# Ordering of the PSUM bank that the attention output transposes, projections and normaliser share, in a raw-Bass transformer-layer kernel

A Trainium2 kernel in raw Bass, reviewed for correctness before it was run.

## The reference

~~~python
import numpy as np
import jax
import jax.numpy as jnp
def _softmax(x, axis=-1):
    return jax.nn.softmax(x, axis=axis)
def _gelu(x):
    return jax.nn.gelu(x, approximate=True)
def _silu(x):
    return jax.nn.silu(x)
def _sigmoid(x):
    return jax.nn.sigmoid(x)
def _layernorm(x, axis=-1, eps=1e-05):
    m = jnp.mean(x, axis=axis, keepdims=True)
    v = jnp.var(x, axis=axis, keepdims=True)
    return (x - m) / jnp.sqrt(v + eps)
def _scatter_add(tgt, idx, src, axis=0):
    return tgt.at[idx].add(src)
def _segment_sum(src, seg, n):
    return jax.ops.segment_sum(src, seg, n)
kernel_name = 'mk_hybrid_d1_jaxref_r8_fb163c'
def setup_inputs(seed: int=0):
    np.random.seed(seed)
    _w = jnp.asarray
    def _L0_attn_a_setup():
        import math
        import jax, jax.numpy as jnp
        import numpy as np
        B, S, D, H = (2, 256, 128, 16)
        HD = D // H
        key = jax.random.key(seed)
        k1, k2, k3 = jax.random.split(key, 3)
        h = jax.random.normal(k1, (B, S, D), dtype=jnp.float32)
        Wqvk = jax.random.normal(k2, (D, 3 * D), dtype=jnp.float32) * (1.0 / math.sqrt(D))
        Wo = jax.random.normal(k3, (D, D), dtype=jnp.float32) * (1.0 / math.sqrt(D))
        return {'h': h, 'Wqvk': Wqvk, 'Wo': Wo}
    _L0_attn_a_in = _L0_attn_a_setup()
    def _L0_attn_b_setup():
        import jax, jax.numpy as jnp
        import numpy as np
        D_MODEL = 128
        N_HEADS = 16
        D_LATENT = 32
        HEAD_DIM = D_MODEL // N_HEADS
        def apply_rope(x):
            B, T, H, D = x.shape
            inv_freq = 1.0 / 10000.0 ** (jnp.arange(0, D, 2, dtype=jnp.float32) / D)
            t = jnp.arange(T, dtype=jnp.float32)
            freqs = t[:, None] * inv_freq[None, :]
            sin_f = jnp.sin(freqs)[None, :, None, :]
            cos_f = jnp.cos(freqs)[None, :, None, :]
            x1, x2 = jnp.split(x, 2, axis=-1)
            return jnp.concatenate([x1 * cos_f - x2 * sin_f, x1 * sin_f + x2 * cos_f], axis=-1)
        key = jax.random.key(seed)
        ks = jax.random.split(key, 10)
        B, T = (4, 512)
        s = lambda fan_in: 1.0 / np.sqrt(fan_in)
        return {'x': jax.random.normal(ks[0], (B, T, D_MODEL), dtype=jnp.float32), 'Wq': jax.random.normal(ks[1], (D_MODEL, D_MODEL), dtype=jnp.float32) * s(D_MODEL), 'bq': jnp.zeros((D_MODEL,), jnp.float32), 'Wdown': jax.random.normal(ks[2], (D_MODEL, D_LATENT), dtype=jnp.float32) * s(D_MODEL), 'bdown': jnp.zeros((D_LATENT,), jnp.float32), 'Wup': jax.random.normal(ks[3], (D_LATENT, 2 * D_MODEL), dtype=jnp.float32) * s(D_LATENT), 'bup': jnp.zeros((2 * D_MODEL,), jnp.float32), 'Wout': jax.random.normal(ks[4], (D_MODEL, D_MODEL), dtype=jnp.float32) * s(D_MODEL), 'bout': jnp.zeros((D_MODEL,), jnp.float32)}
    _L0_attn_b_in = _L0_attn_b_setup()
    def _L0_ffn_setup():
        import jax, jax.numpy as jnp
        import numpy as np
        from jax import lax
        D_MODEL = 128
        D_FF = 512
        NUM_EXPERTS = 24
        TOP_K = 2
        key = jax.random.key(seed)
        ks = jax.random.split(key, 7)
        s1 = 1.0 / np.sqrt(D_MODEL)
        s2 = 1.0 / np.sqrt(D_FF)
        x = jax.random.normal(ks[0], (2, 128, D_MODEL), dtype=jnp.float32)
        gate_w = jax.random.uniform(ks[1], (D_MODEL, NUM_EXPERTS), jnp.float32, -s1, s1)
        gate_b = jax.random.uniform(ks[2], (NUM_EXPERTS,), jnp.float32, -s1, s1)
        w1 = jax.random.uniform(ks[3], (NUM_EXPERTS, D_MODEL, D_FF), jnp.float32, -s1, s1)
        b1 = jax.random.uniform(ks[4], (NUM_EXPERTS, D_FF), jnp.float32, -s1, s1)
        w2 = jax.random.uniform(ks[5], (NUM_EXPERTS, D_FF, D_MODEL), jnp.float32, -s2, s2)
        b2 = jax.random.uniform(ks[6], (NUM_EXPERTS, D_MODEL), jnp.float32, -s2, s2)
        return {'x': x, 'gate_w': gate_w, 'gate_b': gate_b, 'w1': w1, 'b1': b1, 'w2': w2, 'b2': b2}
    _L0_ffn_in = _L0_ffn_setup()
    _d = {'L0_attn_a_h': _L0_attn_a_in['h'], 'L0_attn_a_Wqvk': _L0_attn_a_in['Wqvk'], 'L0_attn_a_Wo': _L0_attn_a_in['Wo'], 'L0_attn_b_Wq': _L0_attn_b_in['Wq'], 'L0_attn_b_bq': _L0_attn_b_in['bq'], 'L0_attn_b_Wdown': _L0_attn_b_in['Wdown'], 'L0_attn_b_bdown': _L0_attn_b_in['bdown'], 'L0_attn_b_Wup': _L0_attn_b_in['Wup'], 'L0_attn_b_bup': _L0_attn_b_in['bup'], 'L0_attn_b_Wout': _L0_attn_b_in['Wout'], 'L0_attn_b_bout': _L0_attn_b_in['bout'], 'L0_ffn_gate_w': _L0_ffn_in['gate_w'], 'L0_ffn_gate_b': _L0_ffn_in['gate_b'], 'L0_ffn_w1': _L0_ffn_in['w1'], 'L0_ffn_b1': _L0_ffn_in['b1'], 'L0_ffn_w2': _L0_ffn_in['w2'], 'L0_ffn_b2': _L0_ffn_in['b2']}
    _x0 = _d['L0_attn_a_h']
    _d['L0_attn_a_h'] = jax.random.normal(jax.random.fold_in(jax.random.key(seed), 1), (8, 512, 128), dtype=_x0.dtype)
    del _x0
    return _d
def reference(L0_attn_a_h, L0_attn_a_Wqvk, L0_attn_a_Wo, L0_attn_b_Wq, L0_attn_b_bq, L0_attn_b_Wdown, L0_attn_b_bdown, L0_attn_b_Wup, L0_attn_b_bup, L0_attn_b_Wout, L0_attn_b_bout, L0_ffn_gate_w, L0_ffn_gate_b, L0_ffn_w1, L0_ffn_b1, L0_ffn_w2, L0_ffn_b2):
    def _L0_attn_a_ref(h, Wqvk, Wo):
        import math
        import jax, jax.numpy as jnp
        import numpy as np
        B, S, D, H = (2, 256, 128, 16)
        HD = D // H
        b, s, d = h.shape
        qvk = (h @ Wqvk).reshape(b, s, 3, H, HD)
        q, v, k = (qvk[:, :, 0], qvk[:, :, 1], qvk[:, :, 2])
        scores = jnp.einsum('bshi,bthi->bsth', q, k)
        mask = jnp.where(jnp.arange(s)[None, :] > jnp.arange(s)[:, None], jnp.float32(-jnp.inf), jnp.float32(0.0))
        scores = scores + mask[None, :, :, None]
        scores = scores / math.sqrt(d)
        weights = jax.nn.softmax(scores, axis=2)
        wv = jnp.einsum('bsth,bthi->bshi', weights, v).reshape(b, s, d)
        return wv @ Wo
    def _L0_attn_b_ref(x, Wq, bq, Wdown, bdown, Wup, bup, Wout, bout):
        import jax, jax.numpy as jnp
        import numpy as np
        D_MODEL = 128
        N_HEADS = 16
        D_LATENT = 32
        HEAD_DIM = D_MODEL // N_HEADS
        def apply_rope(x):
            B, T, H, D = x.shape
            inv_freq = 1.0 / 10000.0 ** (jnp.arange(0, D, 2, dtype=jnp.float32) / D)
            t = jnp.arange(T, dtype=jnp.float32)
            freqs = t[:, None] * inv_freq[None, :]
            sin_f = jnp.sin(freqs)[None, :, None, :]
            cos_f = jnp.cos(freqs)[None, :, None, :]
            x1, x2 = jnp.split(x, 2, axis=-1)
            return jnp.concatenate([x1 * cos_f - x2 * sin_f, x1 * sin_f + x2 * cos_f], axis=-1)
        B, T, D = x.shape
        H, Dh = (N_HEADS, HEAD_DIM)
        q = x @ Wq + bq
        kv_latent = x @ Wdown + bdown
        kv = kv_latent @ Wup + bup
        q = q.reshape(B, T, H, Dh)
        kv = kv.reshape(B, T, H, 2 * Dh)
        k, v = jnp.split(kv, 2, axis=-1)
        q = apply_rope(q)
        k = apply_rope(k)
        att = jnp.einsum('bthd,btgd->bthg', q, k) / jnp.sqrt(jnp.float32(Dh))
        att = jax.nn.softmax(att, axis=-1)
        out = jnp.einsum('bthg,btgd->bthd', att, v)
        out = out.reshape(B, T, D)
        return out @ Wout + bout
    def _L0_ffn_ref(x, gate_w, gate_b, w1, b1, w2, b2):
        import jax, jax.numpy as jnp
        import numpy as np
        from jax import lax
        D_MODEL = 128
        D_FF = 512
        NUM_EXPERTS = 24
        TOP_K = 2
        gate_scores = jnp.einsum('bsd,de->bse', x, gate_w) + gate_b
        topk_val, topk_idx = lax.top_k(gate_scores, TOP_K)
        sparse_gates = jax.nn.softmax(topk_val, axis=-1)
        combine = jnp.sum(jax.nn.one_hot(topk_idx, NUM_EXPERTS, dtype=x.dtype) * sparse_gates[..., None], axis=-2)
        h = jax.nn.gelu(jnp.einsum('bsd,edf->besf', x, w1) + b1[None, :, None, :], approximate=False)
        y = jnp.einsum('besf,efd->besd', h, w2) + b2[None, :, None, :]
        out = jnp.einsum('bse,besd->bsd', combine, y)
        return out + x
    x = L0_attn_a_h
    x = x + _L0_attn_a_ref(_layernorm(x, axis=-1), L0_attn_a_Wqvk, L0_attn_a_Wo)
    x = x + _L0_ffn_ref(_layernorm(x, axis=-1), L0_ffn_gate_w, L0_ffn_gate_b, L0_ffn_w1, L0_ffn_b1, L0_ffn_w2, L0_ffn_b2)
    x = x + _L0_attn_b_ref(_layernorm(x, axis=-1), L0_attn_b_Wq, L0_attn_b_bq, L0_attn_b_Wdown, L0_attn_b_bdown, L0_attn_b_Wup, L0_attn_b_bup, L0_attn_b_Wout, L0_attn_b_bout)
    x = x + _L0_ffn_ref(_layernorm(x, axis=-1), L0_ffn_gate_w, L0_ffn_gate_b, L0_ffn_w1, L0_ffn_b1, L0_ffn_w2, L0_ffn_b2)
    return x
_drawn_inputs = setup_inputs
def setup_inputs(seed=0):
    import zlib
    import numpy as np
    out = dict(_drawn_inputs(seed))
    spreads = {'L0_attn_b_bq': (0.0, 0.47),
     'L0_attn_b_bdown': (0.0, 0.423),
     'L0_attn_b_bup': (0.0, 0.306),
     'L0_attn_b_bout': (0.0, 0.1)}
    factors = {'L0_ffn_b1': 5.13, 'L0_ffn_b2': 3.699}
    for name, (base, spread) in spreads.items():
        noise = np.random.default_rng([zlib.crc32(name.encode()), seed]).standard_normal(out[name].shape)
        drawn = base * np.exp(spread * noise) if base else spread * noise
        out[name] = jnp.asarray(drawn.astype(out[name].dtype))
    for name, factor in factors.items():
        out[name] = (out[name] * factor).astype(out[name].dtype)
    return out
~~~

## The kernel before

This version failed with a data race:

~~~text
PsumBankConflict: PSUM bank conflict (core 0): PE WRITE(bank5) and the earlier DVE READ(bank5) both use PSUM bank 5, partitions 0-31, and nothing orders them: the earlier instruction is DVE instruction #876 and engine PE is only synchronized with DVE instructions through #874. Two engines may not access one 2048-byte PSUM bank within the same 32-partition quadrant at the same time, reads included and whether or not their bytes overlap (here partitions 0-127 on DVE and 0-127 on PE): the bank is one single-ported RAM per partition and the hardware does not arbitrate. On trn2 the NEFF runs to completion and NRT reports TRAINIUM_NC_ERROR_TYPE_PSUM_COLLISION (NRT_EXEC_COMPLETED_WITH_ERR, code 1004), a colliding read can return corrupted data and a colliding Activation or DVE write is mostly dropped; measured for every pairing of a PE write, an Activation read or write and a DVE read or write in one block, clean across quadrants and across banks. Order the two with a semaphore wait, or put them on different banks. (neuron-cc's scheduler fences such pairs, in a pass concourse does not run; Tile serializes the accesses to each PSUM bank.)
Prior Instruction I-16954 : DVE TensorTensor wait:S[rs_done]>=31 out=[dt.float32@WV_set+64:[[512, 128], [128, 4], [1, 32]]] in=[dt.float32@bank5_set:[[512, 128], [32, 16], [1, 8]], dt.float32@RS_set:[[16, 128], [1, 16], [0, 8]]] op=AluOpType.mult  update:S[wv_done]++1
[cut]
~~~

Parts that the change does not touch are left out, as marked.

~~~python
from contextlib import ExitStack
import concourse.bass as bass
from concourse import mybir
F32 = mybir.dt.float32
BF16 = mybir.dt.bfloat16
I32 = mybir.dt.int32
ALU = mybir.AluOpType
ACT = mybir.ActivationFunctionType
AX = mybir.AxisListType
P = 128
D = 128
BATCH, SEQ = 8, 512
TILES = BATCH * SEQ // P
TPB = SEQ // P
H, HD = 16, 8
QUADS = H // 4
UNITS = BATCH * QUADS
STEPS = 10
LAG = 15
AHEAD = 6
SPLIT_AHEAD = 2
PT_SLOTS = 2 * STEPS
QS_RING, KT_RING, V_RING = 4, 4, 12
RING = 2 * TPB
EPS = 1e-5
NEG = -1e30
SLOTS = 6
HEADW = 64
HALF = 64
K48 = SLOTS * HD
LATENT = 32
NE, FF = 24, 512
FC = FF // P
GT = 4
TOKENS = TILES * P
REGION = TOKENS + P
DUMMY = NE * REGION
ROW_W = D + 2
STEP = 8
ROW_TILES = STEP * -(-((2 * TOKENS - NE) // P + NE) // STEP)
B2_EXPERTS = 6
SEND_LAG = 3
NOWHERE = 2 * 2 * TOKENS
def hybrid_layer(nc, h, Wqvk, Wo, gate_w, gate_b, w1, w2pack, b1, b2, Wq, bq, Wdown, bdown, Wup, bup, Wout, bout, rope, out):
    ctx = ExitStack()
    with ctx:
        def sb(name, shape, dt=F32):
            return ctx.enter_context(nc.sbuf_tensor(name, shape, dt))
        def ps(name, shape, dt=F32):
            return ctx.enter_context(nc.psum_tensor(name, shape, dt))
        def sem(name):
            return ctx.enter_context(nc.semaphore(name))
        X = sb("X", [P, TILES, D])
        NHALF = sb("NHALF", [P, GT])
        ONE = sb("ONE", [P, 1])
        IDF = sb("IDF", [P, P])
        IDB = sb("IDB", [P, P], BF16)
        LA = sb("LA", [P, 2, P], BF16)
        RA = sb("RA", [P, HALF], BF16)
        LB = sb("LB", [P, 2, P], BF16)
        RB = sb("RB", [P, HALF], BF16)
        WQ = sb("WQ", [D, 3 * D])
        WO = sb("WO", [D, D])
        XN = sb("XN", [P, D])
        XT = sb("XT", [D, P])
        QK = sb("QK", [P, 2, 2, QUADS, TPB, 4 * HD])
        R1 = sb("R1", [P, 2, D])
        QS = sb("QS", [P, QS_RING, 4 * TPB, HEADW], BF16)
        KS = sb("KS", [P, 2, 4 * TPB, HEADW], BF16)
        QT = sb("QT", [P, 2, 2, TPB, P], BF16)
        QT2 = sb("QT2", [P, 2, 2, TPB, P], BF16)
        KT = sb("KT", [P, KT_RING, 2, TPB, P], BF16)
        V = sb("V", [P, V_RING, H, HD + 1])
        PX = sb("PX", [P, 2, 4, 4])
        NM = sb("NM", [P, 2, TPB, 4])
        PT = sb("PT", [P, PT_SLOTS, SEQ])
        OS = sb("OS", [P, 2, SEQ])
        RS = sb("RS", [P, 4 * TPB])
        WV = sb("WV", [P, TPB, D])
        WVT = sb("WVT", [D, TPB, P])
        XG = sb("XG", [P, 2, GT, 2, ROW_W])
        XGT = sb("XGT", [D, GT, P])
# ... lines 83 to 85 left out
        XS = spent_wv[:, 0:2 * D].rearrange("p (a d) -> p a d", a=2)
        XST = spent_wv[:, 2 * D:4 * D].rearrange("p (a t) -> p a t", a=2)
        GW = sb("GW", [D, NE])
        GB = sb("GB", [P, NE])
        ONER = sb("ONER", [1, P])
        UT = sb("UT", [P, P], BF16)
        ONESB = sb("ONESB", [P, P], BF16)
        STAT = sb("STAT", [P, GT, 6])
        MEAN = sb("MEAN", [P, RING])
        VAR = sb("VAR", [P, RING])
        DIFF = sb("DIFF", [P, GT])
        RSD = sb("RSD", [P, RING])
        SHIFT = sb("SHIFT", [P, RING])
        STG = sb("STG", [P, GT, 6])
        MEG = sb("MEG", [P, GT])
        VAG = sb("VAG", [P, GT])
        DIG = sb("DIG", [P, GT])
        RSG = sb("RSG", [P, GT])
        SHG = sb("SHG", [P, GT])
        LG = sb("LG", [P, GT, NE])
        IOTA_E = sb("IOTA_E", [P, NE])
        IOTA_J = sb("IOTA_J", [ROW_TILES, 1])
        DEST = sb("DEST", [P, TILES, 2], I32)
        O1H = [sb(f"O1H{k}", [P, GT, NE]) for k in range(2)]
        CAND = sb("CAND", [P, GT, NE])
        MSK = sb("MSK", [P, GT, NE], BF16)
        TOP = sb("TOP", [P, 2, GT])
        TDIF = sb("TDIF", [P, GT])
        IDX = sb("IDX", [P, GT])
        EXPD = sb("EXPD", [P, GT])
        EXP1 = sb("EXP1", [P, GT])
        RUN0 = sb("RUN0", [P, NE])
        RUN = sb("RUN", [P, NE])
        POSF = sb("POSF", [P, GT, 2])
        POS = sb("POS", [P, 2, GT, 2], I32)
        CE = sb("CE", [ROW_TILES, NE])
        TI = sb("TI", [ROW_TILES, NE], I32)
        TF = sb("TF", [ROW_TILES, NE])
        TEND = sb("TEND", [ROW_TILES, NE])
        ONES_E = sb("ONES_E", [ROW_TILES, NE])
        CMP = sb("CMP", [ROW_TILES, NE])
        ERF = sb("ERF", [ROW_TILES, 2])
        EJ = sb("EJ", [1, ROW_TILES], I32)
        RJ = sb("RJ", [1, ROW_TILES], I32)
        PADR = sb("PADR", [1, NE], I32)
        PAD = sb("PAD", [P, ROW_W])
# ... lines 132 to 138 left out
        XI = sb("XI", [P, STEP, ROW_W])
        XI_I, XG_I, PAD_I = (x.bitcast(I32) for x in (XI[:, :, :], XG[:, :, :, :, :], PAD[:, :]))
        XIT = sb("XIT", [D, 2, P])
# ... lines 142 to 144 left out
        HT = QT[:, :, :, :, :].rearrange("p a g s t -> p (a g s t)").bitcast(F32).rearrange("p (a c t) -> p a c t", a=2, c=FC)
        WARM = sb("WARM", [P, 1])
        SETTLE = sb("SETTLE", [P, 2])
        Y = sb("Y", [P, 4, D])
        YC = in_keys.rearrange("p (a k t d) -> p a k t d", a=4, k=2, t=GT)
# ... lines 150 to 204 left out
        rows_in = nc.dram_tensor("rows_in", [(NE + 1) * REGION, ROW_W], F32, kind="Internal").ap()
        rows_out = nc.dram_tensor("rows_out", [2 * TOKENS, D], F32, kind="Internal").ap()
        rows_out_v = rows_out.rearrange("(k t p) d -> p k t d", p=P, k=2)
        GROUPS = TILES // GT
        R_LINKS = 15
        E_LINKS = 10
        B2_STEPS = 7
        BQ_W = sb("BQ_W", [D, D])
        BQ_B = sb("BQ_B", [1, D])
        BD_W = sb("BD_W", [D, LATENT])
        BD_B = sb("BD_B", [LATENT, 1])
        BU_W = sb("BU_W", [LATENT + 1, 2 * D])
        BO_W = sb("BO_W", [D, D])
        BO_B = sb("BO_B", [1, D])
        ROPE = sb("ROPE", [P, TPB, 2, HD])
        LT = sb("LT", [LATENT + 1, 2, P])
        QKR = in_keys[:, 0:4 * D].rearrange("p (a b h d) -> p a b h d", a=2, b=2, h=H)
        VB = spent_qk[:, 0:8 * D].rearrange("p (a h d) -> p a h d", a=8, h=H)
        T1 = spent_qk[:, 8 * D:12 * D].rearrange("p (a b h d) -> p a b h d", a=2, b=2, h=H)
        T2 = spent_o[:, 0:2 * D].rearrange("p (b h d) -> p b h d", b=2, h=H)
        ROT = in_keys[:, 8 * D:12 * D].rearrange("p (a b h d) -> p a b h d", a=2, b=2, h=H)
        PROD = weights[:, 8 * FF:16 * FF].rearrange("p (a h g d) -> p a h g d", a=2, h=H, g=H)
        ATT = spent_o[:, 2 * D:4 * D].rearrange("p (h g) -> p h g", h=H)
        AMX = sb("AMX", [P, H])
        SH = in_keys[:, 12 * D:16 * D].rearrange("p (a h g) -> p a h g", a=2, h=H)
        EX = spent_qk[:, 12 * D:16 * D].rearrange("p (a h g) -> p a h g", a=2, h=H)
        PROD2 = weights[:, 16 * FF:20 * FF].rearrange("p (g h d) -> p g h d", g=H, h=H)
        ASUM = sb("ASUM", [P, H])
        ARS = sb("ARS", [P, H])
        BWV = spent_o[:, 4 * D:6 * D].rearrange("p (a d) -> p a d", a=2)
        BWVT = spent_o[:, 6 * D:8 * D].rearrange("p (a t) -> p a t", a=2)
# ... lines 236 to 299 left out
        rs_done = sem("rs_done")
        wv_done = sem("wv_done")
        wvT_done = sem("wvT_done")
        wvT_copied = sem("wvT_copied")
# ... lines 304 to 317 left out
        STATS_J = {4: 0, 5: 1, 6: 2, 7: 3, 8: 4, 10: 5}
        NORM_J = {11: 0, 12: 1, 18: 2, 19: 3}
        NUMBERS_J, TURN_J, COPY_J, SECOND_J, LOGITS_J, EXP_J, RANKS_J = 15, 20, 21, 22, 28, 42, 48
        TOP_J = {30: 0, 31: 1, 34: 2, 35: 3, 36: 4, 37: 5, 38: 6, 40: 7, 41: 8, 44: 9, 45: 10, 46: 11}
        ROWS_J = {50: 0, 51: 1, 54: 2, 55: 3}
        LN_J = {2: 0, 4: 1, 5: 2, 6: 3, 8: 4, 10: 5}
# ... lines 324 to 862 left out
        def attb_dve(dve):
# ... lines 864 to 871 left out
            def slot(T, s, g):
# ... lines 873 to 879 left out
                V = (s - 1) % RING
# ... lines 881 to 953 left out
                sp.dma_start(W2[:, a:a + B2_EXPERTS, :],
                             w2pack[a:a + B2_EXPERTS, :, :].rearrange("e p n -> p e n")).then_inc(w2_in, 16)
            sp.dma_start(B1[:, :], b1).then_inc(w2_in, 16)
            attb_load(sp)
            for c in range(NE // B2_EXPERTS):
                if c > 0:
                    sp.wait_ge(b2_split, B2_STEPS * c)
                sp.dma_start(B2F[:, :], b2[:, c * B2_EXPERTS * D:(c + 1) * B2_EXPERTS * D].broadcast_to(
                    [96, B2_EXPERTS * D])).then_inc(b2_in, 16)
            experts_sp(sp, 0)
            experts_sp(sp, 1)
            sp.wait_ge(out_sent, 16 * GROUPS)
        def split_parts(pool, u):
            q, k = (QK[:, u // QUADS % 2, i, u % QUADS].rearrange("p t (h d) -> p (t h) d", d=HD) for i in range(2))
            qs, ks = (m[:, :, 0:K48].rearrange("p h (c d) -> p h c d", c=SLOTS) for m in (QS[:, u % QS_RING], KS[:, u % 2]))
            rq, rk = (R1[:, i, :].rearrange("p (h d) -> p h d", h=H) for i in range(2))
            def spread(x, n):
                return x.unsqueeze(2).broadcast_to([P, H, n, HD])
            def ones(n):
                return ONE[:, :].unsqueeze(2).unsqueeze(3).broadcast_to([P, H, n, HD])
            pool.wait_ge(qk_copied, TPB * (u // QUADS + 1))
            wait(pool, q2T_done, u - QS_RING + 1)
            wait(pool, kT_done, u - 1)
            pool.tensor_tensor(qs[:, :, 0:3, :], spread(q, 3), ones(3), ALU.mult).then_inc(hi_done, 1)
            pool.tensor_tensor(ks[:, :, 2:5, :], spread(k, 3), ones(3), ALU.mult).then_inc(hi_done, 1)
            pool.wait_ge(hi_done, 2 * u + 2)
            pool.tensor_tensor(rq, q, qs[:, :, 2, :], ALU.subtract).then_inc(r1_done, 1)
            pool.tensor_tensor(rk, k, ks[:, :, 2, :], ALU.subtract).then_inc(r1_done, 1)
            pool.wait_ge(r1_done, 2 * u + 2)
            pool.tensor_tensor(qs[:, :, 3:6:2, :], spread(rq, 2), ones(2), ALU.mult).then_inc(mid_done, 1)
            pool.tensor_tensor(ks[:, :, 0:6:5, :], spread(rk, 2), ones(2), ALU.mult).then_inc(mid_done, 1)
            pool.wait_ge(mid_done, 2 * u + 2)
            pool.tensor_tensor(qs[:, :, 4, :], rq, qs[:, :, 5, :], ALU.subtract).then_inc(parts_done, 1)
            pool.tensor_tensor(ks[:, :, 1, :], rk, ks[:, :, 5, :], ALU.subtract).then_inc(parts_done, 1)
        def normalize(pool, T):
            r = T % RING
            if T % GT == 0:
                pool.wait_ge(f_rstd, T // GT + 1)
            wait(pool, xT_done, T)
            pool.tensor_scalar(XN[:, :], row_at(X, T), MEAN[:, r:r + 1], RSD[:, r:r + 1], ALU.add,
                               ALU.mult).then_inc(xn_done, 1)
        @block.gpsimd
        def _(pool):
            pool.memset(NHALF[:, :], -0.5).then_inc(const_a, 1)
            pool.memset(ONE[:, :], 1.0).then_inc(const_a, 1)
            pool.memset(IDF[:, :], 0.0).then_inc(const_a, 1)
            pool.memset(IDB[:, :], 0.0).then_inc(const_a, 1)
            pool.memset(LA[:, :, :], 0.0).then_inc(const_a, 1)
            pool.memset(LB[:, :, :], 0.0).then_inc(const_a, 1)
            pool.memset(RA[:, :], 0.0).then_inc(const_a, 1)
            pool.memset(RB[:, :], 0.0).then_inc(const_a, 1)
            pool.memset(QS[:, :, :, :], 0.0).then_inc(const_a, 1)
            pool.memset(KS[:, :, :, 0:K48 + 2], 1.0).then_inc(const_a, 1)
            pool.memset(KS[:, :, :, K48 + 2:HEADW], 0.0).then_inc(const_a, 1)
            pool.wait_ge(const_a, 11)
            for m in (IDF, IDB):
                pool.affine_select(out=m[:, :], in_=m[:, :], compare_op=ALU.not_equal, fill=1.0, base=0,
                                   pattern=[[-1, P]], channel_multiplier=1).then_inc(const_ready, 1)
            count = [2]
            def mark(x, width, op, fill, base, step, by_row):
                pool.affine_select(out=x, in_=x, compare_op=op, fill=fill, base=base, pattern=[[step, width]],
                                   channel_multiplier=by_row).then_inc(const_ready, 1)
                count[0] += 1
            halves = (slice(0, HALF), slice(HALF, P))
            pool.wait_ge(const_ready, count[0])
            for rows in halves:
                mark(RA[rows, :], HALF, ALU.is_ge, NEG, 0, -1, 1)
                mark(RB[rows, :], HALF, ALU.is_ge, NEG, 0, 1, -1)
                for half in range(2):
                    mark(LA[rows, half, :], P, ALU.not_equal, 1.0, HALF * half, -1, 1)
                    mark(LB[rows, half, :], P, ALU.not_equal, 1.0, HALF * half, -1, 1)
            pool.wait_ge(const_ready, count[0])
            for half in range(2):
                pool.memset(LA[:, half, HALF * half + HALF - 1:HALF * half + HALF], 0.0).then_inc(const_ready, 1)
                pool.memset(LB[:, half, HALF * half:HALF * half + 1], 0.0).then_inc(const_ready, 1)
                count[0] += 2
            pool.wait_ge(const_ready, count[0])
            for rows in halves:
                mark(RA[rows, :], HALF, ALU.not_equal, NEG, 1 - HALF, 0, 1)
                mark(LA[rows, 1, 0:HALF], HALF, ALU.not_equal, 1.0, 1 - HALF, 0, 1)
                mark(RB[rows, :], HALF, ALU.not_equal, NEG, 0, 0, 1)
                mark(LB[rows, 0, HALF:P], HALF, ALU.not_equal, 1.0, 0, 0, 1)
            pool.wait_ge(const_ready, count[0])
            ffn_consts_pool(pool)
            for u in range(-AHEAD - 1, UNITS + 9):
                for g in range(GROUPS):
                    if u == 4 * g + 12:
                        route_settle(pool, g)
                        route_keep(pool, g, g % 2, GT * g)
                    if u in (4 * g + 12, 4 * g + 13):
                        route_send(pool, g, g % 2, ((0, 1), (2, 3))[u - 4 * g - 12])
                if unit(u + SPLIT_AHEAD):
                    split_parts(pool, u + SPLIT_AHEAD)
                for g in range(GROUPS):
                    if u == max(4 * g - 8, -AHEAD - 1):
                        group_deviation(pool, g, g % 2)
                if exists(u + AHEAD + 1):
                    normalize(pool, u + AHEAD + 1)
                if 1 <= u <= B2_STEPS * (NE // B2_EXPERTS):
                    split_b2(pool, u - 1)
                for g in range(GROUPS):
                    if u == 4 * g + 6:
                        route_deviation(pool, g)
            pool.wait_ge(b2_split, B2_STEPS * (NE // B2_EXPERTS))
            experts_pool(pool, 0)
            attb_pool(pool)
            experts_pool(pool, 1)
        @block.tensor
        def _(pe):
            def rows_of(j):
                return slice(HEADW * (j % 2), HEADW * (j % 2) + HEADW)
            def x_transpose(T):
                u = T - AHEAD
                pe.wait_ge(xn_done, T + 1)
                wait(pe, wv_done, ready(u - 2))
                wait(pe, x1_done, batches_added(u))
                wait(pe, v_copied, T)
                pe.transpose(psM[:, 0:P], XN[:, :], IDF[:, :]).then_inc(xT_done, 1)
            def project(T):
                pe.wait_ge(xT_copied, T + 1)
                pe.matmul(psM[:, 0:3 * D], XT[:, :], WQ[:, :], start=True, stop=True).then_inc(qkv_done, 1)
            def transposes(src, done):
                for g in range(2):
                    for t in range(TPB):
                        mm = pe.transpose(psT[:, g, t, :], src[:, 4 * t + 2 * g:4 * t + 2 * g + 2, :], IDB[:, :])
                mm.then_inc(done, 1)
            def q_transposes(u):
                pe.wait_ge(parts_done, 2 * u + 2)
                wait(pe, q2T_copied, u - 1)
                wait(pe, kT_copied, u)
                transposes(QS[:, u % QS_RING], qT_done)
            def k_transposes(u):
                pe.wait_ge(qT_copied, u + 1)
                transposes(KS[:, u % 2], kT_done)
            def q2_transposes(u):
                pe.wait_ge(m_done, u + 1)
                pe.wait_ge(kT_copied, ready(u + 2))
                transposes(QS[:, u % QS_RING], q2T_done)
            def mask(diagonals, rows, left, right, m, done):
                for half in range(2):
                    mm = pe.matmul(diagonals[:, :, HALF * half:HALF * half + HALF], left[rows, half, :],
                                   right[rows, :].unsqueeze(1).broadcast_to([HALF, m, HALF]), start=False,
                                   stop=(half == 1), skip_group_check=True)
                mm.then_inc(done, 1)
            def scoresA(n, u, k):
                bank = psA[n % 2]
                if k == 0:
                    pe.wait_ge(kT_copied, u + 1)
                wait(pe, max_done, n - 1)
                if k < 4:
                    parts, diagonals = [(k, 3, 0)], bank[:, 384:512].unsqueeze(1)
                elif k < 8:
                    parts, diagonals = [(k - 4, 2, 0), (k - 4, 0, 384)], bank[:, 256:512].rearrange("p (m t) -> p m t", m=2)
                else:
                    parts, diagonals = [(k - 8, 1, 0), (k - 6, 1, 256)], bank[:, :].rearrange("p (m t) -> p m t", m=2)[:, :, P:2 * P]
                for i, (j, t, at) in enumerate(parts):
                    rows = slice(HEADW * (j % 2), HEADW * (j % 2) + K48)
                    pe.matmul(bank[:, at:at + (t + 1) * P], QT[rows, u % 2, j // 2, t, :],
                              KT[rows, u % KT_RING, j // 2, 0:t + 1, :], start=(i == 0), stop=False, skip_group_check=True)
                mask(diagonals, rows_of(k), LA, RA, diagonals.shape[1], scoresA_done)
            def scoresB(m, u, k):
                bank = psB[m % 2]
                if k == 0:
                    pe.wait_ge(q2T_copied, u + 1)
                wait(pe, exp_done, m - 1)
                if k < 4:
                    parts, diagonals = [(k, 0, 0)], bank[:, 0:P].unsqueeze(1)
                elif k < 8:
                    parts, diagonals = [(k - 4, 1, 0), (k - 4, 3, 384)], bank[:, :].rearrange("p (m t) -> p m t", m=4)[:, 0:4:3, :]
                else:
                    parts, diagonals = [(k - 8, 2, 0), (k - 6, 2, 256)], bank[:, :].rearrange("p (m t) -> p m t", m=2)[:, :, 0:P]
                for i, (j, t, at) in enumerate(parts):
                    rows = slice(HEADW * (j % 2), HEADW * (j % 2) + K48 + 2)
                    pe.matmul(bank[:, at:at + (TPB - t) * P], KT[rows, u % KT_RING, j // 2, t, :],
                              QT2[rows, u % 2, j // 2, t:TPB, :], start=(i == 0), stop=False, skip_group_check=True)
                mask(diagonals, rows_of(k), LB, RB, diagonals.shape[1], scoresB_done)
            def pv(u, piece):
                T0, slot0 = u // QUADS * TPB, u % 2 * STEPS
                pe.wait_ge(exp_done, STEPS * u + (4, 4, 8, 10)[piece])
                if piece == 0:
                    pe.wait_ge(v_copied, T0 + TPB)
                    wait(pe, o_copied, u)
                for t, q0, q1 in (((0, 0, 256),), ((0, 256, 512),), ((1, 128, 512),), ((3, 384, 512), (2, 256, 512)))[piece]:
                    for j in range(4):
                        if t == 0:
                            p_ = PT[:, slot0 + j, q0:q1]
                        if t == 1:
                            p_ = PT[:, slot0 + 4 + j, 0:384]
                        if t == 2:
                            p_ = PT[:, slot0 + 8 + j % 2, 256 * (j // 2):256 * (j // 2) + 256]
                        if t == 3:
                            p_ = PT[:, slot0 + 4 + j, 384:512]
                        mm = pe.matmul(psO[32 * j:32 * j + HD + 1, q0:q1], V[:, (T0 + t) % V_RING, 4 * (u % QUADS) + j, :], p_,
                                       start=(piece == 0), stop=(t == 2), skip_group_check=True)
                if piece == 3:
                    mm.then_inc(pv_done, 1)
            def o_transposes(u):
                pe.wait_ge(o_copied, u + 1)
                pe.wait_ge(v_copied, ready(u + 2 + AHEAD + 1))
                wait(pe, x1_done, batches_added(u + 2))
                for t in range(TPB):
                    mm = pe.transpose(psM[:, t * P:(t + 1) * P], OS[:, u % 2, t * P:(t + 1) * P], IDF[:, :])
                mm.then_inc(oT_done, 1)
            def wv_transposes(b):
                pe.wait_ge(wv_done, QUADS * (b + 1))
                for t in range(TPB):
                    mm = pe.transpose(psM[:, t * P:(t + 1) * P], WV[:, t, :], IDF[:, :])
                mm.then_inc(wvT_done, 1)
            def out_project(b):
                pe.wait_ge(wvT_copied, b + 1)
                for t in range(TPB):
                    mm = pe.matmul(psM[:, t * P:(t + 1) * P], WVT[:, t, :], WO[:, :], start=True, stop=True)
                mm.then_inc(wo_done, 1)
            def slot(n, u, k):
                if unit(u):
                    scoresA(n, u, k)
                if 0 <= n - LAG < STEPS * UNITS:
                    scoresB(n - LAG, (n - LAG) // STEPS, (n - LAG) % STEPS)
                if unit(u - 2) and k in (0, 2, 4, 7):
                    pv(u - 2, (0, 2, 4, 7).index(k))
                if k == 0 and u % 4 == 2 and 0 <= (u - 6) // 4 < BATCH:
                    wv_transposes((u - 6) // 4)
                if k == 1 and unit(u - 1):
                    q2_transposes(u - 1)
                if k == 2 and u % 4 == 2 and 0 <= (u - 6) // 4 < BATCH:
                    out_project((u - 6) // 4)
                if k == 3 and unit(u + 1):
                    q_transposes(u + 1)
                if k == 4 and exists(u + AHEAD):
                    x_transpose(u + AHEAD)
                if k == 5 and unit(u + 1):
                    k_transposes(u + 1)
                if k == 6 and exists(u + AHEAD):
                    project(u + AHEAD)
                if k == 9 and unit(u - 2):
                    o_transposes(u - 2)
                for g, j in routes(n):
                    if j == TURN_J:
                        route_transpose(pe, g, g % 2)
                    if j == LOGITS_J:
                        route_logits(pe, g)
                    if j == RANKS_J:
                        route_ranks(pe, g)
            pe.wait_ge(f_const, 11)
            pe.wait_ge(f_w_in, 32)
            pe.wait_ge(const_ready, 26)
            pe.wait_ge(w_in, 32)
            pe.wait_ge(const_v, 9)
            over_steps(slot)
            pe.wait_ge(x1_done, BATCH)
            experts_pe(pe, 0)
            pe.wait_ge(b_w_in, 16 * 9)
            pe.wait_ge(f_y, ROW_TILES)
            attb_pe(pe)
            pe.wait_ge(b_x, TILES)
            experts_pe(pe, 1)
        @block.scalar
        def _(act):
            def xT_copy(T):
                act.wait_ge(xT_done, T + 1)
                act.activation(XT[:, :], psM[:, 0:P], ACT.Copy).then_inc(xT_copied, 1)
            def qkv_copy(T):
                b = T // TPB
                act.wait_ge(qkv_done, T + 1)
                wait(act, parts_done, 2 * QUADS * (b - 1))
                act.activation(QK[:, b % 2, :, :, T % TPB, :],
                               psM[:, :].rearrange("p (i q c) -> p i q c", i=4, q=QUADS)[:, 0:3:2], ACT.Copy).then_inc(qk_copied, 1)
                act.activation(V[:, T % V_RING, :, 0:HD], psM[:, D:2 * D].rearrange("p (h d) -> p h d", h=H),
                               ACT.Copy).then_inc(v_copied, 1)
            def qT_copy(u):
                act.wait_ge(qT_done, u + 1)
                act.activation(QT[:, u % 2], psT, ACT.Copy).then_inc(qT_copied, 1)
            def kT_copy(u):
                act.wait_ge(kT_done, u + 1)
                act.activation(KT[:, u % KT_RING], psT, ACT.Copy).then_inc(kT_copied, 1)
            def exps(m, u, k):
                if k == 0:
                    wait(act, pv_done, u - 1)
                act.wait_ge(scoresB_done, m + 1)
                act.activation(PT[:, m % PT_SLOTS, :], psB[m % 2][:, :], ACT.Exp, scale=float(D) ** -0.5).then_inc(exp_done, 1)
            def o_copy(u):
                act.wait_ge(pv_done, u + 1)
                wait(act, oT_done, u - 1)
                act.activation(OS[:, u % 2, :], psO[:, :], ACT.Copy).then_inc(o_copied, 1)
            def wvT_copy(b):
                act.wait_ge(wvT_done, b + 1)
                act.activation(WVT[:, :, :], psM[:, :].rearrange("p (t c) -> p t c", t=TPB), ACT.Copy).then_inc(wvT_copied, 1)
            def slot(n, u, k):
                if 0 <= n - LAG < STEPS * UNITS:
                    exps(n - LAG, (n - LAG) // STEPS, (n - LAG) % STEPS)
                if k == 0 and u % 4 == 2 and 0 <= (u - 6) // 4 < BATCH:
                    wvT_copy((u - 6) // 4)
                if k == 3 and unit(u + 1):
                    qT_copy(u + 1)
                if k == 4 and exists(u + AHEAD):
                    xT_copy(u + AHEAD)
                if k == 5 and unit(u + 1):
                    kT_copy(u + 1)
                if k == 6 and exists(u + AHEAD):
                    qkv_copy(u + AHEAD)
                if k == 7 and unit(u - 2):
                    o_copy(u - 2)
                for g, j in routes(n):
                    if j in NORM_J:
                        route_normalize(act, g, g % 2, GT * g, NORM_J[j])
                    if j == COPY_J:
                        route_copy(act, g)
                    if j == SECOND_J:
                        route_second(act, g, g % 2)
                    if j == EXP_J:
                        route_exp(act, g)
            over_steps(slot)
            experts_act(act, 0)
            act.wait_ge(b_w_in, 16 * 9)
            attb_act(act)
            experts_act(act, 1)
        @block.vector
        def _(dve):
            def q2T_copy(u):
                dve.wait_ge(q2T_done, u + 1)
                dve.tensor_copy(QT2[:, u % 2], psT).then_inc(q2T_copied, 1)
            def maxes(n, u, k):
                bank, par = psA[n % 2], u % 2
                dve.wait_ge(scoresA_done, n + 1)
                if k < 4:
                    a = dve.tensor_reduce(NM[:, par, 3, k:k + 1], bank[:, :], AX.X, ALU.max, negate=True)
                elif k < 8:
                    a = dve.tensor_reduce(PX[:, par, k - 4, :], bank[:, :].rearrange("p (m t) -> p m t", m=4), AX.X, ALU.max)
                else:
                    a = dve.tensor_reduce(NM[:, par, 1, k - 8:4:2], bank[:, :].rearrange("p (m t) -> p m t", m=2), AX.X, ALU.max,
                                          negate=True)
                a.then_inc(max_done, 1)
            def m_parts(u):
                par, qs = u % 2, QS[:, u % QS_RING]
                m = NM[:, par].rearrange("p t h -> p (t h)")
                dve.wait_ge(max_done, STEPS * (u + 1))
                dve.tensor_reduce(NM[:, par, 2, :], PX[:, par, :, 0:3], AX.X, ALU.max, negate=True)
                dve.tensor_scalar(NM[:, par, 0, :], PX[:, par, :, 3], -1.0, None, ALU.mult).then_inc(nm_done, 1)
                dve.wait_ge(nm_done, u + 1)
                dve.wait_ge(qT_done, u + 1)
                dve.tensor_copy(qs[:, :, K48], m).then_inc(m_hi_done, 1)
                dve.wait_ge(m_hi_done, u + 1)
                dve.tensor_tensor(qs[:, :, K48 + 1], m, qs[:, :, K48], ALU.subtract).then_inc(m_done, 1)
            def weigh(u):
                q = u % QUADS
                o = psM[:, :].rearrange("p (t j c) -> p t j c", t=TPB, j=4)
                rs = RS[:, :].rearrange("p (t j) -> p t j", t=TPB)
                dve.wait_ge(oT_done, u + 1)
                dve.reciprocal(rs, o[:, :, :, HD]).then_inc(rs_done, 1)
                dve.wait_ge(rs_done, u + 1)
                if q == 0:
                    wait(dve, wvT_done, u // QUADS)
                dve.tensor_tensor(WV[:, :, 32 * q:32 * q + 32].rearrange("p t (j d) -> p t j d", j=4), o[:, :, :, 0:HD],
                                  rs.unsqueeze(3).broadcast_to([P, TPB, 4, HD]), ALU.mult).then_inc(wv_done, 1)
            def add_attention(b):
                dve.wait_ge(wo_done, b + 1)
                dve.tensor_tensor(tiles_at(X, TPB * b, TPB), tiles_at(X, TPB * b, TPB),
                                  psM[:, :].rearrange("p (t c) -> p t c", t=TPB), ALU.add).then_inc(x1_done, 1)
            def slot(n, u, k):
                if unit(u):
                    maxes(n, u, k)
                if k == 9 and unit(u):
                    m_parts(u)
                if k == 2 and unit(u - 1):
                    q2T_copy(u - 1)
                if k == 2 and u % 4 == 2 and 0 <= (u - 6) // 4 < BATCH:
                    add_attention((u - 6) // 4)
                if k == 9 and unit(u - 2):
                    weigh(u - 2)
                for g in range(2, GROUPS):
                    j = n - STEPS * (4 * g - 9)
                    if j in LN_J:
                        if j == 2:
                            dve.wait_ge(x_in[g], 16)
                        if j == 5:
                            dve.wait_ge(f_rstd, g - 1)
                            dve.wait_ge(xn_done, GT * (g - 1))
                        group_stats(dve, g, GT * g, g % 2, LN_J[j])
                for g, j in routes(n):
                    if j in STATS_J:
                        if j == 4:
                            dve.wait_ge(x1_done, g + 1)
                        route_stats(dve, g, GT * g, STATS_J[j])
                    if j == NUMBERS_J:
                        route_numbers(dve, g, g % 2, GT * g)
                    if j in TOP_J:
                        route_top(dve, g, TOP_J[j])
                    if j in ROWS_J:
                        route_rows(dve, g, g % 2, ROWS_J[j])
            dve.memset(psO[:, :], 0.0).then_inc(const_v, 1)
            dve.memset(V[:, :, :, HD], 1.0).then_inc(const_v, 1)
            dve.memset(SEL3[:, :], 0.0).then_inc(const_v, 1)
            dve.memset(B2M[:, :], 1.0).then_inc(const_v, 1)
            dve.wait_ge(const_v, 4)
            for k in range(2):
                dve.memset(B2M[0:32 * k + 32, k:k + 1], 0.0).then_inc(const_v, 1)
            for part in range(3):
                dve.memset(SEL3[32 * part:32 * part + 1, :], 1.0).then_inc(const_v, 1)
            dve.memset(LT[LATENT:LATENT + 1, :, :], 1.0).then_inc(b_const, 1)
            for g in range(2):
                dve.wait_ge(x_in[g], 16)
# ... lines 1355 to 1369 left out
_OUTS = [((BATCH, SEQ, D), 'float32')]
# ... lines 1371 to 1376 left out
def kernel(**inputs):
# ... lines 1378 to 1404 left out
    for name, x in given.items():
        a = _np.ascontiguousarray(x)
        arrays[f"in_{name}_dram"] = a
        args.append(nc.dram_tensor(f"in_{name}_dram", a.shape, _mybir.dt.from_np(a.dtype), kind="ExternalInput").ap())
    for i, (shape, dtype) in enumerate(_OUTS):
        dt = _mybir.dt.from_np(_np.dtype(dtype))
        args.append(nc.dram_tensor(f"out_{i}_dram", shape, dt, kind="ExternalOutput").ap())
# ... lines 1412 to 1415 left out
~~~

## The change

The kernel runs causal attention, a routed expert layer, a second attention over heads and the expert layer again, with hand-written semaphores on every engine. One PSUM tensor, `psM`, serves in turn the input transposes, the QKV projection, the transposes of the attention output and the output projection. The change makes PE wait on `wv_done` in `o_transposes(u)`, so that DVE has finished weighing unit u-1 out of `psM` before unit u is transposed into it.

~~~diff
--- before.py
+++ after.py
@@ -1150,8 +1150,9 @@
             def o_transposes(u):
                 pe.wait_ge(o_copied, u + 1)
                 pe.wait_ge(v_copied, ready(u + 2 + AHEAD + 1))
                 wait(pe, x1_done, batches_added(u + 2))
+                wait(pe, wv_done, u)
                 for t in range(TPB):
                     mm = pe.transpose(psM[:, t * P:(t + 1) * P], OS[:, u % 2, t * P:(t + 1) * P], IDF[:, :])
                 mm.then_inc(oT_done, 1)
             def wv_transposes(b):
~~~

## The check

The check is the build for the chip, then a run in the instruction-level simulator with its race detector on. The run must end, and the outputs must be finite and agree with the reference within bounds. The ways it can end:

A. it passes
B. a data race: two accesses to the same memory (SBUF, PSUM or DRAM) that nothing orders, a PSUM bank conflict among them
C. a semaphore race: a wait that different increments can meet, or an increment or clear that is not ordered with a wait and can change what the wait sees
D. deadlock or hang: instructions wait on each other for ever, whether the build finds the cycle, the simulator stops, or the run times out
E. NaN or inf turns up in an output or on the way
F. wrong values: finite, but they differ from the reference by more than the check allows
G. a read of memory that was never written or still holds another tile's data, or an access out of bounds
H. the build refuses the kernel: no space, an operand or instruction that the hardware rules do not allow, or a check of the builder such as low-precision accumulation
I. the chip stops the program with an error

## The review, before the run

**The reported race.** The DVE instruction waits for `rs_done>=31`, so it is the multiply of `weigh(30)`, issued in slot u=32, k=9. The next PE writer of `psM` is `o_transposes(31)` in slot u=33, k=9.
- Until slot 25, `x_transpose` carries `wait(pe, wv_done, ready(u - 2))`. Up to slot 31, `wait(pe, max_done, n - 1)` in `scoresA` also puts PE behind older DVE work.
- Both are gone in slots 32 and 33. The new `wait(pe, wv_done, u)` asks for 31, which is exactly `weigh(0..30)`. The race is closed.

**Other `psM` hand-offs.**
- `weigh(31)` to `wv_transposes(7)`: `pe.wait_ge(wv_done, QUADS * (b + 1))` asks for 32. Safe.
- `wv_transposes` to `out_project`: `wvT_copied` orders the ACT read. Safe.
- `add_attention(7)` to the experts: `pe.wait_ge(x1_done, BATCH)`. Safe.
- QKV reads to `o_transposes`: the `v_copied` wait. Safe if `ready` clamps at 32, as its uses suggest.
- The Trainium skill's PSUM page requires order per bank and quadrant for any two engines, and these waits give it.

**Can the new wait deadlock?** `o_transposes(u)` in slot u+2 needs `weigh(u-1)` from slot u+1. That needs `oT_done>=u`, from the preceding `o_transposes(u-1)`, and for q==0 an earlier `wvT_done`. No dependency points to a later slot, and the new wait points to an earlier one. `weigh` adds one to `wv_done` per unit, 32 in all. For u=0 the helper gets 0, as its other uses already do. No cycle.

**psT, psA, psB, psO.**
- `q_transposes` waits for `q2T_copied` and `kT_copied`, `k_transposes` for `qT_copied`, and `q2_transposes` for `kT_copied` through unit u+1. Safe.
- psA is guarded by `max_done`, psB by `exp_done` and psO by `o_copied`. Safe.

**The tail after slot 33.** The earlier run stopped there, so nothing later has been proved. Group 7 of the routing lies wholly in that tail, because its statistics wait for `x1_done` 8.

The Pool loop is `for u in range(-AHEAD - 1, UNITS + 9)`. With `UNITS` = 8*4 = 32 this is range(-7, 41), and the last u is 40. `GROUPS` = 32//4 = 8, so g reaches 7.

The sends run under `if u in (4 * g + 12, 4 * g + 13)`, with tiles `((0, 1), (2, 3))[u - 4 * g - 12]`. For g=7 the two values are 40 and 41.
- u=40 settles, keeps and sends tiles 0 and 1.
- u=41 is never visited, so tiles 2 and 3 of the last group, 256 tokens, are not sent by this loop.
- Group 6 uses 36 and 37, so only the last group is cut short.

After the loop come first `pool.wait_ge(b2_split, ...)` and `experts_pool(pool, 0)`. Unless that unseen function issues the missing half, the scatters into `rows_in` fall short.

The code's other final waits use full constants (`16 * GROUPS`, `TILES`, `ROW_TILES`). A wait for all sent rows would then stay below its value: each DMA completion adds 16, and the increments of the missing DMAs never come. The expert row loads, and then PE, ACT and DVE, would stand for ever.

If the wait were counted from what was issued, the expert loads would instead read unwritten rows of `rows_in`, which gives NaN or an uninitialised read.

**Secondary doubt.** The routing bank in the tail also loses the incidental order that `scoresA` gave. `route_transpose(7)` needs explicit waits on group 6's DVE reads, and those bodies are not shown.

**Numerics.** The change touches no value. The fp32 attention path and the -1e30 mask are unaffected.

**Least trust:** the upper bound of the Pool loop against `4 * g + 13`.

Chances: A 0.25, B 0.08, C 0.02, D 0.54, E 0.02, F 0.04, G 0.04, H 0.005, I 0.005.

Forecast: D.

## The result

The version deadlocked.

~~~text
DeadlockException: Deadlock detected!
simulate(): machine quiescent with 37 timeline(s) still parked — deadlock:
  core 0 I-17132: parked on SemWait { wait: SyncWait { sync_type: semaphore, id: 153, ant_name: Some("f_xiT"), wait_mode: sem_ge_imm, wait_value: Some(1), wait_reg: None }, receive_overhead_ns: 7 }
  core 0 I-17134: parked on DeviceAcquire { device: Engine { engine: DVE, component: WAIT_STAGE }, role: OTHER, parts: DeviceParts { mask: 65535, mode: 0 } }
  core 0 I-17136: parked on DeviceAcquire { device: Engine { engine: DVE, component: WAIT_STAGE }, role: OTHER, parts: DeviceParts { mask: 65535, mode: 0 } }
  core 0 I-17138: parked on DeviceAcquire { device: Engine { engine: DVE, component: WAIT_STAGE }, role: OTHER, parts: DeviceParts { mask: 65535, mode: 0 } }
  core 0 I-17140: parked on DeviceAcquire { device: Engine { engine: DVE, component: WAIT_STAGE }, role: OTHER, parts: DeviceParts { mask: 65535, mode: 0 } }
  core 0 I-17142: parked on DeviceAcquire { device: Engine { engine: DVE, component: WAIT_STAGE }, role: OTHER, parts: DeviceParts { mask: 65535, mode: 0 } }
  core 0 I-17144: parked on DeviceAcquire { device: Engine { engine: DVE, component: WAIT_STAGE }, role: OTHER, parts: DeviceParts { mask: 65535, mode: 0 } }
  core 0 I-17146: parked on DeviceAcquire { device: Engine { engine: DVE, component: WAIT_STAGE }, role: OTHER, parts: DeviceParts { mask: 65535, mode: 0 } }
  core 0 I-17148: parked on DeviceAcquire { device: Engine { engine: DVE, component: WAIT_STAGE }, role: OTHER, parts: DeviceParts { mask: 65535, mode: 0 } }
  core 0 I-178: parked on SemWait { wait: SyncWait { sync_type: semaphore, id: 134, ant_name: Some("r_scat1"), wait_mode: sem_ge_imm, wait_value: Some(512), wait_reg: None }, receive_overhead_ns: 0 }
  core 0 I-19357: parked on SemWait { wait: SyncWait { sync_type: semaphore, id: 155, ant_name: Some("f_up"), wait_mode: sem_ge_imm, wait_value: Some(1), wait_reg: None }, receive_overhead_ns: 4 }
  core 0 I-2063: parked on SemWait { wait: SyncWait { sync_type: semaphore, id: 158, ant_name: Some("f_y"), wait_mode: sem_ge_imm, wait_value: Some(1), wait_reg: None }, receive_overhead_ns: 35 }
  core 0 I-2065: parked on DeviceAcquire { device: Engine { engine: Pool, component: WAIT_STAGE }, role: OTHER, parts: DeviceParts { mask: 65535, mode: 0 } }
  core 0 I-8488: parked on DeviceAcquire { device: Engine { engine: PE, component: WAIT_STAGE }, role: OTHER, parts: DeviceParts { mask: 65535, mode: 0 } }
  core 0 I-8488: parked on SemWait { wait: S
~~~

## The repair

A later version passed the same check. Against the failing version:

~~~diff
--- before.py
+++ after.py
@@ -1029,19 +1029,19 @@
                 count[0] += 2
             pool.wait_ge(const_ready, count[0])
             for rows in halves:
                 mark(RA[rows, :], HALF, ALU.not_equal, NEG, 1 - HALF, 0, 1)
                 mark(LA[rows, 1, 0:HALF], HALF, ALU.not_equal, 1.0, 1 - HALF, 0, 1)
                 mark(RB[rows, :], HALF, ALU.not_equal, NEG, 0, 0, 1)
                 mark(LB[rows, 0, HALF:P], HALF, ALU.not_equal, 1.0, 0, 0, 1)
             pool.wait_ge(const_ready, count[0])
             ffn_consts_pool(pool)
-            for u in range(-AHEAD - 1, UNITS + 9):
+            for u in range(-AHEAD - 1, UNITS + 10):
                 for g in range(GROUPS):
                     if u == 4 * g + 12:
                         route_settle(pool, g)
                         route_keep(pool, g, g % 2, GT * g)
                     if u in (4 * g + 12, 4 * g + 13):
                         route_send(pool, g, g % 2, ((0, 1), (2, 3))[u - 4 * g - 12])
                 if unit(u + SPLIT_AHEAD):
                     split_parts(pool, u + SPLIT_AHEAD)
                 for g in range(GROUPS):
~~~

## Why

**The fault.** The Pool loop ends one trip too early:

`for u in range(-AHEAD - 1, UNITS + 9):`

- With `AHEAD = 6` and `UNITS` = 8 * 4 = 32 this is range(-7, 41). The last trip is u=40.
- `GROUPS` = 32 // 4 = 8, so the last group is g=7.
- The sends stand under `if u in (4 * g + 12, 4 * g + 13)`. For g=7 that means u=40 with tiles (0, 1) and u=41 with tiles (2, 3).
- Trip 41 does not exist. `route_send(pool, 7, 1, (2, 3))` is never issued, and 256 tokens are not sent.
- Group 6 uses trips 36 and 37, so no other group loses a send.

**How the message follows.** The parked wait that matters is `r_scat1` with value 512.
- The buffer index of group 7 is `g % 2` = 1, which fits the name.
- The odd groups are 1, 3, 5 and 7: four groups of four tiles. At two choices per token and 16 per DMA completion, 4 * 4 * 2 * 16 = 512.
- Without two tiles of group 7, four DMAs are missing. The semaphore can then reach only 512 - 64 = 448.

The body of `route_send` is left out, so one DMA per tile and choice is inferred. The exact match with 512 supports it.

**Order in code.** On Pool the loop comes first, then `pool.wait_ge(b2_split, B2_STEPS * (NE // B2_EXPERTS))`, then `experts_pool(pool, 0)`. No line shown from the end of the loop through `experts_pool(pool, 0)` sends routing rows. The waiter on `r_scat1` therefore waits for increments that no instruction reached by Pool will make. This wait is starved of the missing half of group 7.

The parked waits `f_xiT` >= 1, `f_up` >= 1 and `f_y` >= 1 each await a first increment. They fit an expert phase whose first rows never arrive, with DVE, Pool and PE instructions queued at their wait stages. Which engine holds the `r_scat1` wait is not printed. `experts_sp(sp, 0)` is the likely place.

**The repair.** `UNITS + 10` adds exactly trip u=41. Nothing else in the loop body fires there, given the evident meaning of `unit` and `exists`:
- `split_parts` would need unit 43, and `normalize` would need tile 48.
- `split_b2` ends at 7 * 4 = 28.
- `group_deviation` has its last trip at 4 * 7 - 8 = 20, and `route_deviation` at 4 * 7 + 6 = 34.

The added trip sends the missing half of the last group. It supplies the absent work instead of lowering a wait, so it is a cure. That version passed, and the bound is its only difference.

**What has nothing to do with it.** The new line `wait(pe, wv_done, u)` is the same in the failing and the passing version. It orders the PE write of `o_transposes(u)` after `weigh(u - 1)` on DVE. The race report named the multiply that waits for `rs_done>=31`, which is `weigh(30)`, and `o_transposes(31)` now waits for 31. The loop bound was the same in the earlier version. That run stopped at the bank conflict and never showed the shortfall.

**Not settled.** The final value of `r_scat1` is not printed, and the list of 37 parked timelines is cut.

## On a chip

Yes: the missing DMAs are missing from the program itself, so the wait for 512 would never be met on a chip, and the execute would end in the timeout. This rests on the code and on the Trainium skill's page on debugging hangs, which names unsatisfiable semaphore waits as a cause; it was not run on a chip.

## The review in hindsight

The review chose D and named the cause. The deciding step was to put numbers on the last trip: "For g=7 the two values are 40 and 41", set against a loop whose last u is 40, giving "u=41 is never visited".

It did not stop at the edited line. It noted that "The earlier run stopped there, so nothing later has been proved", and it went through the tail of the program on that ground.

It also said what would decide between a hang and an uninitialised read: whether the wait for sent rows uses a full constant or a count of what was issued. It inferred the full constant from the code's other final waits. The tool's `wait_value: Some(512)` fits that.

Its trace of the new wait held as well. The new wait in `o_transposes(u)` needs `weigh(u-1)`, which comes from an earlier slot, and the passing version keeps that line unchanged. The secondary doubt about the routing bank in the tail is answered by the same passing run.

## What to carry to other kernels

When a fix removes a failure that stopped the run, the code after that point may be running for the first time, so review it as if it were new. In a software-pipelined loop, work out for each stage the trip of its last item, here `4 * g + 13` with g=7, and compare it with the last value that `range` really yields. Then compare each final wait with the sum of the increments actually issued: a wait for the full count hangs when a dropped trailing trip held some of its increments.
